# A change to a kernel

A Trainium2 kernel in raw Bass. Each change is traced through the code before it is run; then its result is given, and at the end why.

## The inputs

The reference program's inputs, by name, type and shape:

~~~text
x: float32 [64, 32, 256]
ctx_1024: float32 [64, 257, 256]
mask_BxS2_bf1: bool [64, 257]
L0_xattn_ln_x_g: float32 [256]
L0_xattn_ln_x_b: float32 [256]
L0_xattn_ln_l_g: float32 [256]
L0_xattn_ln_l_b: float32 [256]
L0_xattn_qn_g: float32 [64]
L0_xattn_kn_g: float32 [64]
L0_xattn_Wq: float32 [256, 1024]
L0_xattn_Wkv: float32 [256, 2048]
L0_xattn_Wout: float32 [1024, 256]
L0_xattn_bout: float32 [256]
L0_attn_Wq: float32 [256, 256]
L0_attn_Wk: float32 [256, 256]
L0_attn_Wv: float32 [256, 256]
L0_attn_Wo: float32 [256, 256]
L0_attn_qn_w: float32 [16]
L0_attn_kn_w: float32 [16]
L0_ffn_gate_w: float32 [256, 64]
L0_ffn_shared_gate_w: float32 [256, 1]
L0_ffn_shared_gate_up_w: float32 [256, 1024]
L0_ffn_shared_down_w: float32 [512, 256]
L0_ffn_expert_gate_up_w: float32 [64, 256, 256]
L0_ffn_expert_down_w: float32 [64, 128, 256]
L1_xattn_wq: float32 [256, 16, 64]
L1_xattn_wk: float32 [256, 16, 64]
L1_xattn_wv: float32 [256, 16, 64]
L1_xattn_wo: float32 [16, 64, 256]
L1_xattn_bo: float32 [256]
L1_attn_c_attn_w: float32 [768, 256]
L1_attn_c_attn_b: float32 [768]
L1_attn_q2l_w: float32 [32, 16]
L1_attn_q2l_b: float32 [32]
L1_attn_kv2l_w: float32 [32, 16]
L1_attn_kv2l_b: float32 [32]
L1_attn_l2o_w: float32 [16, 32]
L1_attn_l2o_b: float32 [16]
L1_attn_wqk_w: float32 [32, 32]
L1_attn_wqk_b: float32 [32]
L1_attn_cproj_w: float32 [256, 256]
L1_attn_cproj_b: float32 [256]
L1_ffn_weight: float32 [256, 256]
L1_ffn_aux_weight1: float32 [256, 256]
L1_ffn_aux_weight2: float32 [256, 256]
L1_ffn_bias: float32 [256]
~~~

## The kernel

This version passes the check below. Parts that the changes do not touch are left out, as marked.

~~~python
from collections import namedtuple
from contextlib import ExitStack, contextmanager
import numpy as np
import concourse.bass as bass
from concourse import mybir
F32 = mybir.dt.float32
BF16 = mybir.dt.bfloat16
U32 = mybir.dt.uint32
F32R = mybir.dt.float32r
U8 = mybir.dt.uint8
ALU = mybir.AluOpType
ACT = mybir.ActivationFunctionType
AX = mybir.AxisListType
P = 128
B, S, D = 64, 32, 256
NT = B * S // P
BT = P // S
FC = D // P
H, DH = 16, 64
INNER = H * DH
# ... lines 21 to 28 left out
LN_EPS = 1e-5
# ... lines 30 to 36 left out
class Kit:
    def __init__(self, nc, ctx, dram):
# ... lines 39 to 41 left out
        self.X = ctx.enter_context(nc.sbuf_tensor("residual", [P, NT, D], F32))
        self.ident = ctx.enter_context(nc.sbuf_tensor("ident", [P, P], F32))
        self.ident16 = ctx.enter_context(nc.sbuf_tensor("ident16", [P, P], BF16))
        self.neg_half = ctx.enter_context(nc.sbuf_tensor("neg_half", [P, 2 * H], F32))
# ... lines 46 to 67 left out
    def sems(self, stage, names):
        return named({n: self.semaphore(f"{stage}_{n}") for n in names.split()})
# ... lines 70 to 73 left out
def hold(engine, sem, value, passed):
    engine.wait_ge(sem, value)
    engine.sem_inc(passed, 1)
def row_stats(nc, dve, rows, stats, mean_var, stats_done, aggr_done, base=0):
# ... lines 78 to 82 left out
def inv_root(nc, pool, neg_half, out, value, scale, shift, op, done_scaled, n_scaled, done):
    nc.gpsimd.tensor_scalar(out, value, scale, shift, ALU.mult, op).then_inc(done_scaled, 1)
    pool.wait_ge(done_scaled, n_scaled)
    nc.gpsimd.tensor_tensor(out, out, neg_half, ALU.pow).then_inc(done, 1)
class Norm:
    def __init__(self, kit, stage, stack):
        self.kit, self.nc = kit, kit.nc
# ... lines 90 to 103 left out
    def ready(self, dve, count=1):
        dve.wait_ge(self.s.rstd, count)
    def rows(self, out, n, rstd=None):
        rstd = self.m.rstd[:, bass.ds(n, 1)] if rstd is None else rstd
# ... lines 108 to 128 left out
        self.kit, self.weights = kit, weights
# ... lines 130 to 151 left out
def keyed_vector(front, dve):
    kit, nc, m, s, wk = front.kit, front.kit.nc, front.m, front.s, front.weights.mk
    RB, KEYS, ROWS, NK = front.RB, front.KEYS, front.ROWS, front.NK
    rows_bank, norm_bank, key_bank, raw_in = front.rows_bank, front.norm_bank, front.key_bank, front.raw_in
    def norm_stats(n, k, loads):
        if isinstance(n, int):
            past(dve, s.aggr, n * KF)
        dve.wait_ge(raw_in[k], loads * 16)
        for c in range(KF):
            nc.vector.bn_stats(m.stats[:, c, :], m.raw[:, k, c, :]).then_inc(s.stats, 1)
        hold(dve, s.stats, (n + 1) * KF, s.passed_dve)
        for c in range(KF):
            nc.vector.bn_aggr(m.mv[:, k, c, :], m.stats[:, c, :]).then_inc(s.aggr, 1)
    def norm_rows(n, k, b):
        dve.wait_ge(s.rstd, n + 1)
        if not isinstance(n, int) or n >= RB:
            dve.wait_ge(s.rT_ps, n + (1 - RB))
            dve.wait_ge(s.r_lo, n + (1 - RB))
        for c in range(KF):
            nc.vector.scalar_tensor_tensor(m.rows[:, b, c, :], m.raw[:, k, c, :], m.mv[:, k, c, 0:1], wk.g_x[:],
                                           ALU.subtract, ALU.mult).then_inc(s.cent, 1)
        dve.wait_ge(s.cent, (n + 1) * KF)
        for c in range(KF):
            nc.vector.scalar_tensor_tensor(m.rows[:, b, c, :], m.rows[:, b, c, :], m.rstd[:, k, c:c + 1], wk.b_x[:],
                                           ALU.mult, ALU.add).then_inc(s.rows, 1)
# ... lines 177 to 190 left out
    return named(dict(norm_stats=norm_stats, norm_rows=norm_rows, rows_low=rows_low, keys=keys, key_sums=key_sums))
def keyed_pool(front, pool):
    kit, nc, m, s, wk = front.kit, front.kit.nc, front.m, front.s, front.weights.mk
    RB, KEYS, ROWS, NK = front.RB, front.KEYS, front.ROWS, front.NK
    rows_bank, norm_bank, key_bank, raw_in = front.rows_bank, front.norm_bank, front.key_bank, front.raw_in
    def rstd(n, k):
        hold(pool, s.aggr, (n + 1) * KF, s.passed_pool)
        inv_root(nc, pool, kit.neg_half[:, 0:KF], m.rstd[:, k, :], m.mv[:, k, :, 1], 1.0, LN_EPS, ALU.add, s.eps, n + 1, s.rstd)
# ... lines 199 to 209 left out
    return named(dict(rstd=rstd, key_norms=key_norms, last_key=last_key))
def keyed_scalar(front, act):
    kit, nc, m, s, wk = front.kit, front.kit.nc, front.m, front.s, front.weights.mk
# ... lines 213 to 237 left out
def keyed_tensor(front, pe):
    kit, nc, m, s, wk = front.kit, front.kit.nc, front.m, front.s, front.weights.mk
# ... lines 240 to 283 left out
    def norms_T(n):
        pe.wait_ge(s.rk3, n * 4 + 4)
        pe.wait_ge(s.sums, n + 1)
        for t in range(KF):
            mm = nc.tensor.matmul(norm_bank[:, t * P:(t + 1) * P], m.rk3[:, t, :], kit.ident16[:], start=True, stop=True)
        mm.then_inc(s.rkT_ps, 1)
    def spread(n):
        pe.wait_ge(s.rkT, n + 1)
        for e in range(2):
            for i in range(2):
                rows = slice(DH * i, DH * i + S)
# ... lines 295 to 298 left out
def latent_queries(kit, cross, front, ahead):
    nc, d = kit.nc, kit.dram
    X = kit.X
    XP = 4
# ... lines 303 to 309 stand in the diff
            g_l=([P, D], F32), b_l=([P, D], F32), g_x=([B, D], F32), b_x=([B, D], F32), gain=([P, 4], F32),
            wq=([P, FC, INNER], F32), wk=([P, FC, INNER], F32), cent=([P, 2, D], F32), ln=([P, 2, D], F32), hi=([P, 2, D], F32R), lo=([P, 2, D], F32R),
            lnT=([P, 2, FC, P], F32), ksq=([P, INNER], F32), qsq=([P, INNER], F32), q=([P, 2, INNER], F32), key=([P, 2, INNER], F32),
            ssk=([P, 2, H], F32), ssq=([P, 2, H], F32), rq=([P, 2, H], F32), rk=([P, 2, H], F32),
            qT=([P, 2, BT, NP_, S], F32), kT=([P, 2, BT, NP_, S], F32), last=([B, D], F32), mvl=([B, 1, 2], F32), rl=([B, 1], F32),
# ... lines 315 to 321 stand in the diff
        ln_stored, qT_stored, kT_stored = kit.pair("lat", "ln_stored"), kit.pair("lat", "qT_stored"), kit.pair("lat", "kT_stored")
        def past(engine, sem, value):
            if not isinstance(value, int) or value > 0:
                engine.wait_ge(sem, value)
        with nc.Block(no_gpsimd_drain=True) as block:
            @block.sync
            def _(sp):
                x_tiles = d.x.rearrange("(t p) d -> p t d", p=P)
                def rows(i):
                    part = slice(i * NT // XP, (i + 1) * NT // XP)
# ... lines 332 to 339 stand in the diff
                        sp.dma_start(m.gain[half * DH:(half + 1) * DH, i:i + 1], g.unsqueeze(1)).then_inc(s.w_in, 16)
                rows(1)
                sp.dma_start(m.wk[:], d.Wkv[:, 0:INNER].rearrange("(f p) n -> p f n", p=P)).then_inc(s.wk_in, 16)
                for i in range(2, XP):
                    rows(i)
                sp.dma_start(m.last[:], d.ctx[:, CTX - 1, :]).then_inc(s.last_in, 16)
                for sb, src in ((m.g_x, d.ln_x_g), (m.b_x, d.ln_x_b)):
                    sp.dma_start(sb[:], src.partition_broadcast(B)).then_inc(s.last_in, 16)
# ... lines 348 to 350 left out
                sp.dma_start(m.valid[:], d.mask).then_inc(s.valid_in, 16)
                for u in range(NT // 2):
                    for k in range(2):
                        n = u * 2 + k
                        sp.wait_ge(s.hi, n + 1)
                        sp.dma_start(d.lat_hi[n], m.hi[:, k, :].bitcast(F32)).then_inc(ln_stored[k], 16)
                        sp.wait_ge(s.lo, n + 1)
                        sp.dma_start(d.lat_lo[n], m.lo[:, k, :].bitcast(F32)).then_inc(ln_stored[k], 16)
# ... lines 359 to 361 left out
                        sp.wait_ge(s.kT, (n + 1) * 2)
                        sp.dma_start(d.kT0[:, bass.ts(n, BT)], m.kT[:, k]).then_inc(kT_stored[k], 16)
                sp.wait_ge(s.last_hi, 2)
                sp.wait_ge(s.last3, 1)
                sp.dma_start(d.last_parts, m.last3[:].bitcast(F32)).then_inc(s.last_out, 16)
# ... lines 367 to 374 left out
                sp.wait_ge(fs.set, 4)
# ... lines 376 to 380 left out
            def _(dve):
                f = keyed_vector(front, dve)
                nc.vector.memset(kit.neg_half[:], -0.5).then_inc(s.half, 1)
                nc.vector.memset(m.mask[:], 0.0).then_inc(s.set, 1)
                def moments(tiles):
                    for t in tiles:
                        dve.wait_ge(x_in[t * XP // NT], 16)
                        nc.vector.bn_stats(m.stats[:, t, :], X[:, t, :]).then_inc(s.stats, 1)
                    for t in tiles:
                        dve.wait_ge(s.stats, t + 1)
                        nc.vector.bn_aggr(m.mv[:, t, :], m.stats[:, t, :]).then_inc(s.aggr, 1)
                def variances(tiles, count):
                    part = slice(tiles.start, tiles.stop)
                    dve.wait_ge(s.r1, count)
                    nc.vector.tensor_tensor(m.var2[:, part], m.r1[:, part], m.r1[:, part], ALU.mult).then_inc(s.r1sq, 1)
                    dve.wait_ge(s.r1sq, count)
                    nc.vector.tensor_tensor(m.var2[:, part], m.var2[:, part], m.mv[:, part, 1], ALU.mult).then_inc(s.var2, 1)
                def roots(tiles, count):
                    part = slice(tiles.start, tiles.stop)
                    dve.wait_ge(s.r2, count)
                    nc.vector.tensor_tensor(m.r[:, part], m.r1[:, part], m.r2[:, part], ALU.mult).then_inc(s.r, 1)
# ... lines 402 to 412 stand in the diff
                    dve.sem_inc(kT_stored[k], 16)
                def normed(n, k):
                    nc.vector.scalar_tensor_tensor(m.cent[:, k, :], X[:, n, :], m.mv[:, n, 0:1], m.g_l[:], ALU.subtract, ALU.mult).then_inc(s.cent, 1)
                    dve.wait_ge(s.cent, n + 1)
                    if not isinstance(n, int) or n >= 2:
                        dve.wait_ge(s.lnT_ps, n + (-1))
                        dve.wait_ge(s.lo, n + (-1))
                    nc.vector.scalar_tensor_tensor(m.ln[:, k, :], m.cent[:, k, :], m.r[:, bass.ds(n, 1)], m.b_l[:], ALU.mult, ALU.add).then_inc(s.ln_ready, 1)
# ... lines 421 to 429 stand in the diff
                def queries(n, k):
                    dve.wait_ge(s.rq, n + 1)
                    dve.wait_ge(s.q_copied, n + 1)
                    scaled(m.q[:, k, :], m.rq[:, k, :], s.qh)
                def keys(n, k):
                    dve.wait_ge(s.rk, n + 1)
                    dve.wait_ge(s.k_copied, n + 1)
                    scaled(m.key[:, k, :], m.rk[:, k, :], s.kh)
                def queries_T(n, k, stores):
                    dve.wait_ge(qT_stored[k], stores * 16)
                    dve.wait_ge(s.qT_ps, n * 2 + 1)
                    nc.vector.tensor_scalar(m.qT[:, k, :, 0:HP, :], kit.psum(6).rearrange("p (a b t) -> p b a t", a=HP, b=BT), m.gain[:, 2:3], None, ALU.mult).then_inc(s.qT_low, 1)
                def biased(n):
                    return nc.vector.tensor_tensor(X[:, n, :], X[:, n, :], cross.m.bo[:], ALU.add)
                def step(n):
                    k = n % 2
                    query_sums(n + 1, 1 - k)
                    keys(n, k)
# ... lines 448 to 502 stand in the diff
                queries_T(n, 0, u + 1)
                f.norm_stats(2, 0, 2)
                f.rows_low(0, 0)
                key_sums(n + 1, 1)
                queries(n + 1, 1)
                for t in range(n - 2, n + 2):
                    added = biased(t)
# ... lines 510 to 513 left out
                f.norm_stats(3, 1, 2)
# ... lines 515 to 528 left out
            def _(pool):
                f = keyed_pool(front, pool)
                nc.gpsimd.memset(fm.one[:], 1.0).then_inc(fs.set, 1)
                nc.gpsimd.memset(fm.tails[:].bitcast(F32), 0.0).then_inc(fs.set, 1)
                nc.gpsimd.memset(fm.rk3[:], 0.0).then_inc(fs.set, 1)
                nc.gpsimd.memset(fm.rkb[:], 1.0).then_inc(fs.set, 1)
                def first_roots(tiles, calls):
                    part = slice(tiles.start, tiles.stop)
                    hold(pool, s.aggr, tiles.stop, s.passed)
                    inv_root(nc, pool, kit.neg_half[:, 0:len(tiles)], m.r1[:, part], m.mv[:, part, 1], 1.0, LN_EPS, ALU.add, s.eps, calls + 1, s.r1)
                def second_roots(tiles, calls, count):
                    part = slice(tiles.start, tiles.stop)
                    hold(pool, s.var2, count, s.passed)
                    inv_root(nc, pool, kit.neg_half[:, 0:len(tiles)], m.r2[:, part], m.var2[:, part], 1.0, LN_EPS, ALU.add, s.eps, calls + 1, s.r2)
                pool.wait_ge(s.half, 1)
# ... lines 544 to 553 stand in the diff
                def step(n):
                    inverse_norms(n + 1, 1 - n % 2)
                    low(n + 2, n % 2, n // 2 + 2)
# ... lines 557 to 585 stand in the diff
                f.last_key(0, 0)
                f.last_key(1, 1)
                f.rstd(2, 0)
                f.rstd(3, 1)
                f.key_norms(0)
            @block.scalar
            def _(act):
                f = keyed_scalar(front, act)
                def rows_T(n, k):
                    act.wait_ge(s.lnT_ps, n + 1)
                    nc.scalar.copy(m.lnT[:, k].rearrange("p f t -> p (f t)"), kit.psum(0)[:, 0:FC * P]).then_inc(s.lnT, 1)
                def high(n, k, stores):
                    act.wait_ge(s.ln_ready, n + 1)
                    act.wait_ge(ln_stored[k], stores * 32)
                    nc.scalar.copy(m.hi[:, k, :], m.ln[:, k, :]).then_inc(s.hi, 1)
# ... lines 601 to 607 left out
                def key_squares(n, k):
                    act.wait_ge(s.k_ps, n + 1)
                    past(act, s.kss, n)
                    nc.scalar.activation(m.ksq[:], kit.bank[1][:].rearrange("p a t -> p (a t)"), ACT.Square).then_inc(s.k_sq, 1)
                    if not isinstance(n, int) or n >= 2:
                        act.wait_ge(s.kT_ps, n * 2 + (-2))
                    nc.scalar.copy(m.key[:, k, :], kit.bank[1][:].rearrange("p a t -> p (a t)")).then_inc(s.k_copied, 1)
                def queries_T(n, k, stores):
                    act.wait_ge(qT_stored[k], stores * 16)
                    act.wait_ge(s.qT_ps, n * 2 + 2)
                    nc.scalar.activation(m.qT[:, k, :, HP:NP_, :], kit.psum(7).rearrange("p (a b t) -> p b a t", a=HP, b=BT), ACT.Identity, scale=m.gain[:, 2:3]).then_inc(s.qT_high, 1)
                def keys_T(n, k, stores):
                    act.wait_ge(kT_stored[k], stores * 16)
                    for i, bank in enumerate((1, 6)):
                        act.wait_ge(s.kT_ps, n * 2 + (i + 1))
                        nc.scalar.copy(m.kT[:, k, :, i * HP:(i + 1) * HP, :], kit.psum(bank).rearrange("p (a b t) -> p b a t", a=HP, b=BT)).then_inc(s.kT, 1)
                def last_rows():
                    act.wait_ge(s.lastn, 1)
                    for i in range(2):
                        nc.scalar.copy(m.last3[:, i, :], m.lastn[:]).then_inc(s.last_hi, 1)
                    act.wait_ge(s.lastT_ps, 1)
                    nc.scalar.copy(m.lastT[:], kit.psum(0)[:, 0:FC * B].rearrange("p (f t) -> p f t", f=FC)).then_inc(s.lastT, 1)
                def last_squares():
                    act.wait_ge(s.kl_ps, 1)
                    act.wait_ge(s.split, 2)
                    nc.scalar.activation(m.high[0:B, 0, :], kit.bank[2][0:B].rearrange("p a t -> p (a t)"), ACT.Square).then_inc(s.kl_sq, 1)
                    nc.scalar.copy(m.high[0:B, 1, :], kit.bank[2][0:B].rearrange("p a t -> p (a t)")).then_inc(s.kl_copied, 1)
                high(0, 0, 1)
                rows_T(0, 0)
                ahead(act)
                high(1, 1, 1)
                rows_T(1, 1)
                query_squares(0, 0)
                key_squares(0, 0)
                def step(n):
                    k, u = n % 2, n // 2
                    query_squares(n + 1, 1 - k)
# ... lines 645 to 655 stand in the diff
                act.wait_ge(fs.cent, 2 * KF)
                front.raw(act, 2, 0)
                front.raw(act, 3, 1)
                query_squares(NT - 1, 1)
                key_squares(NT - 1, 1)
# ... lines 661 to 671 left out
                act.wait_ge(fs.cent, 3 * KF)
# ... lines 673 to 676 left out
                f.key_sums(1)
                f.norms_T(0)
                act.wait_ge(fs.set, 4)
                f.spread(0)
# ... lines 681 to 688 stand in the diff
                    for f in range(FC):
                        mm = nc.tensor.transpose(kit.psum(0)[:, f * P:(f + 1) * P], m.ln[:, k, f * P:(f + 1) * P], kit.ident[:])
                    mm.then_inc(s.lnT_ps, 1)
                def product(lhsT, rows, bank, w, done):
                    for half in range(2):
                        for f in range(FC):
                            mm = nc.tensor.matmul(kit.psum(bank + half)[0:rows, :], lhsT[:, f, :], w[:, f, half * 512:(half + 1) * 512], start=(f == 0), stop=(f == FC - 1))
                    mm.then_inc(done, 1)
                def queries(n, k):
                    pe.wait_ge(s.lnT, n + 1)
                    past(pe, s.q_copied, n)
                    product(m.lnT[:, k], P, 4, m.wq, s.q_ps)
                def keys(n, k):
                    past(pe, s.k_copied, n)
                    product(m.lnT[:, k], P, 2, m.wk, s.k_ps)
                def columns(rows, bank, size, done):
                    for a in range(HP):
                        mm = nc.tensor.transpose(kit.psum(bank)[:, a * size:(a + 1) * size], rows[:, a * P:(a + 1) * P], kit.ident[0:size, 0:size])
                    mm.then_inc(done, 1)
                def queries_T(n, k):
                    pe.wait_ge(s.qh, n + 1)
                    past(pe, s.kT, n * 2)
# ... lines 711 to 713 left out
                def keys_T(n, k):
                    pe.wait_ge(s.kh, n + 1)
                    columns(m.key[:, k, 0:HP * P], 1, P, s.kT_ps)
                    pe.wait_ge(s.qT_low, n + 1)
# ... lines 718 to 755 stand in the diff
                for n in range(NT - 2):
                    step(n)
                queries(NT - 1, 1)
# ... lines 759 to 764 stand in the diff
                keys_T(NT - 2, 0)
                pe.wait_ge(s.k_copied, NT)
                f.keys(0, 0, 0, early_banks)
                f.keys(0, 0, 1, early_banks)
# ... lines 769 to 775 left out
                pe.wait_ge(s.kT, NT * 2)
# ... lines 777 to 785 left out
                pe.wait_ge(fs.kT, 2 * front.KEYS)
                f.spread(0)
class CrossWeights:
    def __init__(self, kit, stack, stage, keyed):
        self.kit, self.keyed = kit, keyed
        self.m = kit.buffers(stack, wv=([P, FC, INNER], F32), wo=([P, NP_, D], F32), bo=([P, D], F32))
        if keyed:
            self.mk = kit.buffers(stack, wk_hi=([P, FC, INNER], F32R), wk_lo=([P, FC, INNER], F32R), sel=([P, 2, P], BF16),
                                  g_x=([P, D], F32), b_x=([P, D], F32), heads=([P, 2, S], F32))
            self.loaded, self.count = kit.semaphore(f"{stage}_loaded"), 16 * 6
        else:
            self.mp = kit.buffers(stack, wkT=([P, NP_, D], F32))
            self.first, self.first_count = kit.semaphore(f"{stage}_first"), 16 * 2
            self.loaded, self.count = kit.semaphore(f"{stage}_loaded"), 16 * 2
# ... lines 800 to 814 left out
def cross_keyed(kit, stage, weights, front, plain, after):
    nc, d = kit.nc, kit.dram
    X, wm, wk = kit.X, weights.m, weights.mk
# ... lines 818 to 1111 left out
def cross_plain(kit, stage, kept, weights, plain, norm, turning, after):
    nc, d = kit.nc, kit.dram
    X, wm, wkT = kit.X, weights.m, weights.mp.wkT
# ... lines 1115 to 1117 left out
    with kit.memory() as st:
# ... lines 1119 to 1149 left out
        with nc.Block(no_gpsimd_drain=True) as block:
# ... lines 1151 to 1169 left out
            def _(dve):
# ... lines 1171 to 1216 left out
                def step(g, j, n, inside, more):
                    if inside:
                        maxima(n + 1, 0)
                        if more and j == 6:
                            queries_T(turn(g + 1), 2, ALL)
                        probs_low(n)
                        softmax(n + 1)
                        if g == 0 and j in (0, 3):
                            total(GN + j // 3)
                        if g == 0 and j in (1, 3):
                            added(GN + j // 3)
                        if more and j == 4:
                            normed_rows(g + 1, turn(g + 1), ALL)
                    elif more:
                        queries_T(turn(g + 1), 4, ALL)
                        queries(g + 1)
                        probs_low(n)
                        maxima(n + 1, 0)
                        softmax(n + 1)
                    else:
                        probs_low(n)
                def last(g):
# ... lines 1239 to 1307 left out
                def step(g, j, n, inside, more):
                    if n + 2 < B:
                        differences(n + 2)
                    if more and j == 4:
                        inverse(g + 1, turn(g + 1), ALL)
                    if more and j == 5:
                        bias(g + 1)
                    if g > 0 and j == 1:
                        after.root(pool, (g - 1) * GN, GN, g - 1)
                    ahead(g, j)
                    if n + 2 < B:
                        parts(n + 2)
# ... lines 1320 to 1336 left out
            def _(act):
# ... lines 1338 to 1365 left out
                def step(g, j, n, inside, more):
                    if inside:
                        if more and j == 5:
                            rows_T(turn(g + 1), ALL)
                        if more and j == 6:
                            queries_T(turn(g + 1), 1, ALL)
                        probs_high(n)
                        exps(n + 1, 0)
                        exps(n + 1, 1)
                        mixed(n, j)
                    elif more:
                        queries_T(turn(g + 1), 3, ALL)
                        queries(g + 1)
                        probs_high(n)
                        exps(n + 1, 0)
                        mixed(n, j)
                        exps(n + 1, 1)
                    else:
                        probs_high(n)
                        mixed(n, j)
                def last(g):
# ... lines 1387 to 1500 left out
                def step(g, j, n, inside, more):
                    if inside:
                        scores(n + 1, 0)
                        if more and j == 5:
                            rows_T(g + 1, ALL, n)
                        if more and j == 6:
                            queries_T(turn(g + 1), 1, ALL, n)
                            queries_T(turn(g + 1), 2, ALL, n)
                        probs_T(n)
                        scores(n + 1, 1)
                        if j == 0:
                            past(pe, s.x_add, g * GN)
                        if more and j == 5:
                            pe.wait_ge(s.xlT, turn(g + 1) + 1)
                        if more and j == 6:
                            pe.wait_ge(s.q_act, turn(g + 1) * 2 + 1)
                            pe.wait_ge(s.q_dve, turn(g + 1) * 2 + 1)
                        mix(n)
                    elif more:
                        queries_T(turn(g + 1), 3, ALL, n)
                        queries_T(turn(g + 1), 4, ALL, n)
                        queries(g + 1)
                        probs_T(n)
                        scores(n + 1, 0)
                        mix(n)
                        scores(n + 1, 1)
                    else:
                        probs_T(n)
                        mix(n)
# ... lines 1530 to 1543 left out
class PlainWeights:
    rotary = False
    def __init__(self, kit, stack, later, queries_in):
        self.kit, self.flat = kit, kit.buffers(later, flat=([P, FC * 4 * D], F32)).flat
        gain = kit.buffers(stack, gain=([P, 2], F32)).gain
# ... lines 1549 to 1551 left out
        self.zeroed, self.loaded, self.count = kit.semaphore("plain_zeroed"), kit.semaphore("plain_loaded"), 16 * (4 + 2 * BT)
# ... lines 1553 to 1564 left out
class RotaryWeights:
    rotary = True
    def __init__(self, kit, stack):
        self.kit = kit
# ... lines 1569 to 1571 left out
        self.zeroed, self.loaded, self.count = kit.semaphore("rotary_zeroed"), kit.semaphore("rotary_loaded"), 16 * (5 + 8)
# ... lines 1573 to 1577 left out
        for src, dst in ((d.cprojT.rearrange("(f p) n -> p f n", p=P), m.wo[:]), (d.cprojb.partition_broadcast(P), m.bo[:]),
                         (d.cos, m.cos[:]), (d.sin, m.sin[:]), (d.causal, m.causal[:])):
# ... lines 1580 to 1584 left out
class RotaryProducts:
    def __init__(self, kit, stack, weights):
        self.kit, self.out = kit, weights
# ... lines 1588 to 1591 left out
        self.count = 16 * 11
# ... lines 1593 to 1595 left out
        for src, dst in ((d.kvb.unsqueeze(1), m.kvb[:]), (d.kv2l.unsqueeze(1).to_broadcast([32, 8, 16]), m.kvr[:]), (d.l2oT.unsqueeze(1).to_broadcast([32, 8, 16]), m.lor[:]),
                         (d.blk, m.blk[:]), (d.cw.rearrange("(c p) n -> p c n", p=P), m.cw[:])):
            engine.dma_start(dst, src).then_inc(s.loaded, 16)
        for i, src in enumerate((d.q2lT, d.kv2lT)):
            engine.dma_start(m.rep[:, i], src.unsqueeze(0).to_broadcast([8, 16, 32])).then_inc(s.loaded, 16)
        for src, dst in ((d.cb, m.cb[:]), (d.q2lb.partition_broadcast(P), m.qlb[:]), (d.kvb.partition_broadcast(P), m.klb[:]), (d.l2ob.partition_broadcast(P), m.lob[:])):
            engine.dma_start(dst, src).then_inc(s.loaded, 16)
    def take(self, dve):
        nc, kit, m, s, w = self.kit.nc, self.kit, self.m, self.s, self.out.m.w
# ... lines 1605 to 1616 left out
        nc, kit, s, w = self.kit.nc, self.kit, self.s, self.out.m.w
# ... lines 1618 to 1622 left out
        nc, kit, m, s = self.kit.nc, self.kit, self.m, self.s
# ... lines 1624 to 1630 left out
    def high(self, act):
# ... lines 1632 to 1653 left out
        nc, kit, m, s = self.kit.nc, self.kit, self.m, self.s
# ... lines 1655 to 1676 left out
def self_attention(kit, stage, weights, norm, ahead, extra, after):
    nc = kit.nc
    X = kit.X
    rotary, wm = weights.rotary, weights.m
    LS = S ** -0.5
    EV = D // H
# ... lines 1683 to 1685 left out
    with kit.stage() as st:
# ... lines 1687 to 1689 left out
        if rotary:
            r = kit.buffers(st, one=([P, P], BF16), causal=([P, HC, S], BF16),
                            lat=([P, 2 * H, S], F32), turn=([P, 2 * H, S], F32), qrT=([P, 512], F32), qb=([P, 1], F32))
# ... lines 1693 to 1709 left out
        with nc.Block(no_gpsimd_drain=True) as block:
# ... lines 1711 to 1769 left out
                def step(n, has):
                    if n == -4:
                        constants()
                    if has(1):
                        shifted(n + 1)
                    if has(-1):
                        add(n - 1)
                    if has(1):
                        softmax(n + 1)
                    if has(6):
                        if n + 6 == NT - GN:
                            norm.ready(dve, NG)
                        rows(n + 6)
                    if has(3):
                        queries_keys(n + 3)
                    if has(4):
                        if rotary:
                            cosines(n + 4)
                        else:
                            key_sums(n + 4)
                    if n == -2:
                        for t in range(NT - GN, NT):
                            norm.tile(dve, t)
# ... lines 1793 to 1801 left out
            def _(pool):
                def inner(n):
                    if rotary:
                        pool.wait_ge(s.lat, n * 2 + 2)
                        past(pool, s.qk, n)
                        lat, turn = (x[:].rearrange("p h (i e) -> p h i e", e=2) for x in (r.lat, r.turn))
# ... lines 1808 to 1816 left out
                def step(n, has):
                    if rotary and has(2):
                        bias(n + 2)
                    if has(4):
                        inner(n + 4)
                    if n == 0:
                        norm.root(pool, NT - GN, GN, NG - 1)
                    if has(-2) and n % GN == 1:
                        after.root(pool, n - 3, GN, (n - 3) // GN)
# ... lines 1826 to 1837 left out
            def _(act):
# ... lines 1839 to 1856 left out
                def values(n):
# ... lines 1858 to 1861 left out
                    src = kit.psum(1)[:, D:2 * D].rearrange("p (a i e) -> p a i e", i=2, e=EV)
# ... lines 1863 to 1892 left out
                def step(n, has):
                    if has(2):
                        queries_T(n + 2)
                    if has(1):
                        exps(n + 1)
                    if has(2):
                        keys_T(n + 2)
                    if has(5):
                        rows_T(n + 5)
                    if has(0):
                        mix_T(n)
                    if rotary and has(2):
                        latent_T(n + 2)
                    if has(4):
                        values(n + 4)
                        inner(n + 4)
                    if extra is not None and n == -4:
                        extra.first_copy(act)
                    if extra is not None and n == -3:
                        extra.second_copy(act)
# ... lines 1913 to 1995 left out
                def step(n, has):
                    if has(1):
                        scores(n + 1)
                    if has(2):
                        queries_keys_T(n + 2, has(3))
                    if has(5):
                        rows_T(n + 5)
                    if has(-1):
                        output(n - 1)
                    if has(0):
                        mix(n, has(1))
                    if rotary and has(2):
                        latent_T(n + 2)
                    if has(4):
                        values(n + 4)
                        project(n + 4)
                    if extra is not None and n == -4:
                        extra.first_product(pe)
                    if extra is not None and n == -3:
                        extra.second_product(pe)
# ... lines 2016 to 2019 left out
class MapWeights:
    def __init__(self, kit, stack):
        self.kit = kit
        self.m = kit.buffers(stack, wT=([P, FC, D], F32), a1T=([P, FC, D], F32), a2=([P, FC, D], F32), b=([P, D], F32), a12=([P, FC, D], F32), w=([P, FC, D], F32))
        self.loaded, self.count = kit.semaphore("map_loaded"), 64
# ... lines 2025 to 2028 left out
        for sb, src in ((m.wT, d.weightT), (m.a1T, d.aux1T), (m.a2, d.aux2)):
# ... lines 2030 to 2048 left out
def tanh_map(kit, weights, norm):
    nc, d = kit.nc, kit.dram
    X = kit.X
# ... lines 2052 to 2129 left out
class MixtureWeights:
    def __init__(self, kit, stack):
        self.kit = kit
        self.m = kit.buffers(stack, wg=([P, FC, E_ + 1], F32), sgu=([P, FC, 2 * IS], F32), sd=([P, IS // P, D], F32), before=([P, P], F32),
                             rank=([P, NT], F32), first=([P, E_], F32), anti=([P, P], F32))
        self.loaded, self.count = kit.semaphore("moe_loaded"), 112
    def load(self, engine):
        m, d = self.m, self.kit.dram
        for sb, src in ((m.wg, d.gates_w), (m.sgu, d.shared_gu), (m.sd, d.shared_down)):
            engine.dma_start(sb[:], src.rearrange("(f p) n -> p f n", p=P)).then_inc(self.loaded, 16)
        for sb, src in ((m.before, d.before), (m.rank, d.rank), (m.first, d.first), (m.anti, d.anti)):
            engine.dma_start(sb[:], src).then_inc(self.loaded, 16)
class ExpertWeights:
    def __init__(self, kit, stack):
        self.kit = kit
        m = kit.buffers(stack, wgu=([P, E_ // 2, FC, 2 * I_], F32), wd=([I_, E_ // 2, D], F32))
        self.wgu, self.wd = m
        self.loaded, self.count = kit.semaphore("experts_early"), 2 * 16 * (E_ // 2)
# ... lines 2148 to 2153 left out
        self.kit = kit
# ... lines 2155 to 2166 left out
def route(kit, weights, norm, kept, early, routed):
    nc, d = kit.nc, kit.dram
    X = kit.X
# ... lines 2170 to 2612 left out
def build(nc, dram):
    d = dram
    with ExitStack() as ctx:
        kit = Kit(nc, ctx, dram)
        with kit.stage() as outer:
# ... lines 2618 to 2620 left out
            with kit.stage() as st:
                plain = PlainWeights(kit, st, outer, queries_in)
                with kit.stage() as inner:
                    kit.last_kT = inner.enter_context(nc.sbuf_tensor("last_kT", [P, NP_, B], F32))
                    cross = CrossWeights(kit, inner, "xa0", True)
# ... lines 2626 to 2631 left out
            with kit.stage() as st:
                turning = RotaryWeights(kit, st)
                with kit.stage() as inner:
                    cross = CrossWeights(kit, inner, "xa1", False)
                    cross_plain(kit, "xa1", kept, cross, plain, norms.lq1, turning, norms.sa1)
                last = MapWeights(kit, st)
                self_attention(kit, "sa1", turning, norms.sa1, last.load, last, norms.map)
                tanh_map(kit, last, norms.map)
def kernel(**inputs):
# ... lines 2641 to 2676 left out
    for i in ("hi", "lo"):
        lat = nc.dram_tensor(f"scratch_lat_{i}", (B * S, D), F32, kind="Internal").ap()
# ... lines 2679 to 2691 left out
~~~

## The check

Each version is built for the chip and then run in the instruction-level simulator with its race detector on. The run must end, and the outputs must be finite and agree with the reference within bounds. A version can fail by a data race, a semaphore race, a deadlock, NaN or inf, wrong values, a read of memory that it has not written, or a refusal by the build. The simulator fills memory that was never written with NaN and refuses most reads of bytes that still belong to an earlier tile.

## Change 1, to the kernel above

~~~diff
--- before.py
+++ after.py
@@ -303,7 +303,8 @@
     HP = NP_ // 2
     fm, fs = front.m, front.s
     early_banks = [kit.psum(2), kit.psum(3)]
-    FIRST, REST = range(NT // XP), range(NT // XP, NT)
+    FIRST, MIDDLE, LAST = range(NT // XP), range(NT // XP, NT // 2), range(NT // 2, NT)
+    LATER = 4
     with kit.stage() as st:
         m = kit.buffers(
             st, stats=([P, NT + 1, 6], F32), mv=([P, NT, 2], F32), r1=([P, NT], F32), var2=([P, NT], F32), r2=([P, NT], F32), r=([P, NT], F32),
@@ -315,7 +316,7 @@
             lastn=([B, D], F32), lastT=([P, FC, B], F32), ssl=([B, H], F32), rkl=([B, H], F32), last3=([B, 3, D], F32R),
             valid=([B, CTX], U8), mask=([B, KF * P + S + LEFT], BF16), sel=([P, 2, P], F32))
         m = named({**m._asdict(), "high": fm.kT[:, 0].rearrange("p a r -> p (a r)")[:, 0:FC * INNER].rearrange("p (f n) -> p f n", f=FC)})
-        s = kit.sems("lat", "w_in wk_in last_in valid_in half set ident16 stats aggr eps r1 r1sq var2 r2 r gain cent ln_ready hi lo lnT_ps lnT k_ps k_sq k_copied kss "
+        s = kit.sems("lat", "norm_in w_in wk_in last_in valid_in half set ident16 stats aggr eps r1 r1sq var2 r2 r gain cent ln_ready hi lo lnT_ps lnT k_ps k_sq k_copied kss "
                      "q_ps q_sq q_copied qss rq_scaled rq rk_scaled rk qh kh qT_ps qT_low qT_high kT_ps kT last_cent passed lastn last_hi last3 lastT_ps lastT kl_ps kl_sq "
                      "kl_copied kl_ss rkl_scaled rkl klh klT_ps klT masked mask_out last_out sel_in high split")
         x_in = kit.several("lat", "x_in", XP)
@@ -332,8 +333,8 @@
                     sp.dma_start(X[:, part, :], x_tiles[:, part, :]).then_inc(x_in[i], 16)
                 rows(0)
                 for sb, src in ((m.g_l, d.ln_l_g), (m.b_l, d.ln_l_b)):
-                    sp.dma_start(sb[:], src.partition_broadcast(P)).then_inc(s.w_in, 16)
-                sp.dma_start(kit.ident[:], d.ident).then_inc(s.w_in, 16)
+                    sp.dma_start(sb[:], src.partition_broadcast(P)).then_inc(s.norm_in, 16)
+                sp.dma_start(kit.ident[:], d.ident).then_inc(s.norm_in, 16)
                 sp.dma_start(m.wq[:], d.Wq.rearrange("(f p) n -> p f n", p=P)).then_inc(s.w_in, 16)
                 for half in range(2):
                     for i, g in enumerate((d.qn_g, d.kn_g)):
@@ -402,11 +403,8 @@
                     dve.wait_ge(s.r, count)
                 moments(FIRST)
                 variances(FIRST, 1)
-                dve.wait_ge(s.w_in, 128)
-                nc.vector.tensor_copy(kit.ident16[:], kit.ident[:]).then_inc(s.ident16, 1)
-                nc.vector.scalar_tensor_tensor(m.gain[:, 2:3], m.gain[:, 0:1], DH ** -0.5, m.gain[:, 1:2], ALU.mult, ALU.mult).then_inc(s.gain, 1)
                 roots(FIRST, 1)
-                dve.wait_ge(s.gain, 1)
+                dve.wait_ge(s.norm_in, 48)
                 for k in range(2):
                     dve.sem_inc(ln_stored[k], 32)
                     dve.sem_inc(qT_stored[k], 16)
@@ -421,9 +419,13 @@
                 def query_sums(n, k):
                     dve.wait_ge(s.q_sq, n + 1)
                     nc.vector.tensor_reduce(m.ssq[:, k, :], m.qsq[:].rearrange("p (h e) -> p h e", h=H), AX.X, ALU.add).then_inc(s.qss, 1)
+                    dve.wait_ge(s.qss, n + 1)
+                    nc.vector.tensor_scalar(m.rq[:, k, :], m.ssq[:, k, :], 1.0 / DH, 1e-16, ALU.mult, ALU.max).then_inc(s.rq_scaled, 1)
                 def key_sums(n, k):
                     dve.wait_ge(s.k_sq, n + 1)
                     nc.vector.tensor_reduce(m.ssk[:, k, :], m.ksq[:].rearrange("p (h e) -> p h e", h=H), AX.X, ALU.add).then_inc(s.kss, 1)
+                    dve.wait_ge(s.kss, n + 1)
+                    nc.vector.tensor_scalar(m.rk[:, k, :], m.ssk[:, k, :], 1.0 / DH, 1e-16, ALU.mult, ALU.max).then_inc(s.rk_scaled, 1)
                 def scaled(rows, inverse, done):
                     nc.vector.tensor_tensor(rows.rearrange("p (h e) -> p h e", h=H), rows.rearrange("p (h e) -> p h e", h=H),
                                             inverse.unsqueeze(2).to_broadcast([rows.shape[0], H, DH]), ALU.mult).then_inc(done, 1)
@@ -448,55 +450,68 @@
                     queries_T(n, k, n // 2 + 1)
                     key_sums(n + 1, 1 - k)
                     if n == 1:
-                        roots(REST, 2)
+                        roots(MIDDLE, 2)
+                    if n == 5:
+                        roots(LAST, 3)
                     if n + 3 < NT:
                         normed(n + 3, 1 - k)
                     queries(n + 1, 1 - k)
-                    if n >= 2:
-                        biased(n - 2)
+                    if 6 <= n < 12:
+                        biased(2 * n - 12)
+                        biased(2 * n - 11)
                 normed(0, 0)
                 normed(1, 1)
-                moments(REST)
+                dve.wait_ge(s.w_in, 80)
+                nc.vector.tensor_copy(kit.ident16[:], kit.ident[:]).then_inc(s.ident16, 1)
+                nc.vector.scalar_tensor_tensor(m.gain[:, 2:3], m.gain[:, 0:1], DH ** -0.5, m.gain[:, 1:2], ALU.mult, ALU.mult).then_inc(s.gain, 1)
+                moments(MIDDLE)
                 normed(2, 0)
                 query_sums(0, 0)
                 key_sums(0, 0)
+                dve.wait_ge(s.gain, 1)
                 queries(0, 0)
                 step(0)
-                variances(REST, 2)
+                variances(MIDDLE, 2)
+                step(1)
+                moments(LAST)
+                f.norm_stats(0, 0, 1)
+                step(2)
+                variances(LAST, 3)
                 dve.wait_ge(s.last_in, 48)
                 row_stats(nc, dve, [m.last[:]], m.stats[0:B, NT:NT + 1, :], m.mvl, s.stats, s.aggr, NT)
-                f.norm_stats(0, 0, 1)
-                step(1)
+                step(3)
                 f.norm_stats(1, 1, 1)
+                step(4)
+                step(5)
                 dve.wait_ge(s.wk_in, 16)
                 nc.vector.tensor_scalar(m.high.bitcast(U32), m.wk[:].bitcast(U32), HIGH, None, ALU.bitwise_and).then_inc(s.high, 1)
+                dve.wait_ge(cross.loaded, cross.count)
+                step(6)
                 dve.wait_ge(s.high, 1)
                 nc.vector.tensor_copy(cross.mk.wk_hi[:], m.high).then_inc(s.split, 1)
-                dve.wait_ge(cross.loaded, cross.count)
-                step(2)
+                nc.vector.scalar_tensor_tensor(m.lastn[:], m.last[:], m.mvl[:, 0, 0:1], m.g_x[:], ALU.subtract, ALU.mult).then_inc(s.last_cent, 1)
+                dve.wait_ge(s.last_cent, 1)
+                dve.wait_ge(s.r2, 4)
+                nc.vector.scalar_tensor_tensor(m.lastn[:], m.lastn[:], m.rl[:, 0:1], m.b_x[:], ALU.mult, ALU.add).then_inc(s.lastn, 1)
+                step(7)
                 nc.vector.tensor_tensor(cross.mk.wk_lo[:], m.wk[:], m.high, ALU.subtract).then_inc(s.split, 1)
+                step(8)
+                dve.wait_ge(s.kl_sq, 1)
+                nc.vector.tensor_reduce(m.ssl[:], m.high[0:B, 0, :].rearrange("p (h e) -> p h e", h=H), AX.X, ALU.add).then_inc(s.kl_ss, 1)
                 dve.wait_ge(s.sel_in, 16)
                 nc.vector.tensor_copy(cross.mk.sel[:], m.sel[:]).then_inc(s.split, 1)
-                nc.vector.scalar_tensor_tensor(m.lastn[:], m.last[:], m.mvl[:, 0, 0:1], m.g_x[:], ALU.subtract, ALU.mult).then_inc(s.last_cent, 1)
-                dve.wait_ge(s.last_cent, 1)
-                dve.wait_ge(s.r2, 3)
-                nc.vector.scalar_tensor_tensor(m.lastn[:], m.lastn[:], m.rl[:, 0:1], m.b_x[:], ALU.mult, ALU.add).then_inc(s.lastn, 1)
-                step(3)
-                f.norm_rows(0, 0, 0)
-                step(4)
-                dve.wait_ge(s.kl_sq, 1)
-                nc.vector.tensor_reduce(m.ssl[:], m.high[0:B, 0, :].rearrange("p (h e) -> p h e", h=H), AX.X, ALU.add).then_inc(s.kl_ss, 1)
-                step(5)
+                step(9)
                 dve.wait_ge(s.rkl, 1)
                 dve.wait_ge(s.kl_copied, 1)
                 scaled(m.high[0:B, 1, :], m.rkl[:], s.klh)
-                step(6)
+                step(10)
                 dve.wait_ge(s.klT_ps, 1)
                 nc.vector.tensor_copy(kit.last_kT[:].rearrange("p a b -> p (a b)"), kit.psum(1)).then_inc(s.klT, 1)
-                step(7)
+                f.norm_rows(0, 0, 0)
+                step(11)
                 f.norm_rows(1, 1, 1)
-                for n in range(8, NT - 2):
-                    step(n)
+                step(12)
+                step(13)
                 n, u = NT - 2, NT // 2 - 1
                 keys(n, 0)
                 query_sums(n + 1, 1)
@@ -544,10 +559,10 @@
                 first_roots(FIRST, 0)
                 second_roots(FIRST, 1, 1)
                 def inverse_norms(n, k):
-                    hold(pool, s.qss, n + 1, s.passed)
-                    inv_root(nc, pool, kit.neg_half[:, 0:H], m.rq[:, k, :], m.ssq[:, k, :], 1.0 / DH, 1e-16, ALU.max, s.rq_scaled, n + 1, s.rq)
-                    hold(pool, s.kss, n + 1, s.passed)
-                    inv_root(nc, pool, kit.neg_half[:, 0:H], m.rk[:, k, :], m.ssk[:, k, :], 1.0 / DH, 1e-16, ALU.max, s.rk_scaled, n + 1, s.rk)
+                    pool.wait_ge(s.rq_scaled, n + 1)
+                    nc.gpsimd.tensor_tensor(m.rq[:, k, :], m.rq[:, k, :], kit.neg_half[:, 0:H], ALU.pow).then_inc(s.rq, 1)
+                    pool.wait_ge(s.rk_scaled, n + 1)
+                    nc.gpsimd.tensor_tensor(m.rk[:, k, :], m.rk[:, k, :], kit.neg_half[:, 0:H], ALU.pow).then_inc(s.rk, 1)
                 def low(n, k, stores):
                     hold(pool, s.hi, n + 1, s.passed)
                     nc.gpsimd.tensor_tensor(m.lo[:, k, :], m.ln[:, k, :], m.hi[:, k, :].bitcast(F32), ALU.subtract).then_inc(s.lo, 1)
@@ -557,29 +572,34 @@
                 low(0, 0, 1)
                 low(1, 1, 1)
                 inverse_norms(0, 0)
-                first_roots(REST, 2)
+                first_roots(MIDDLE, 2)
                 inverse_norms(1, 1)
-                second_roots(REST, 3, 2)
+                second_roots(MIDDLE, 3, 2)
                 low(2, 0, 2)
                 step(1)
+                first_roots(LAST, 4)
+                step(2)
+                second_roots(LAST, 5, 3)
+                f.rstd(0, 0)
+                step(3)
                 hold(pool, s.aggr, NT + 1, s.passed)
-                inv_root(nc, pool, kit.neg_half[0:B, 0:1], m.rl[:], m.mvl[:, :, 1], 1.0, LN_EPS, ALU.add, s.eps, 5, s.r2)
-                f.rstd(0, 0)
-                step(2)
+                inv_root(nc, pool, kit.neg_half[0:B, 0:1], m.rl[:], m.mvl[:, :, 1], 1.0, LN_EPS, ALU.add, s.eps, 7, s.r2)
+                step(4)
                 f.rstd(1, 1)
-                step(3)
-                step(4)
-                hold(pool, s.kl_ss, 1, s.passed)
-                inv_root(nc, pool, kit.neg_half[0:B, 0:H], m.rkl[:], m.ssl[:], 1.0 / DH, 1e-16, ALU.max, s.rkl_scaled, 1, s.rkl)
                 step(5)
-                hold(pool, s.last_hi, 1, s.passed)
-                nc.gpsimd.tensor_tensor(m.last3[:, 2, :], m.lastn[:], m.last3[:, 0, :].bitcast(F32), ALU.subtract).then_inc(s.last3, 1)
-                step(6)
                 pool.wait_ge(s.set, 1)
                 hold(pool, s.valid_in, 16, s.passed)
                 for at, rows in ((0, slice(0, KF * P)), (KF * P + S, slice(KF * P, CTX))):
                     nc.gpsimd.tensor_scalar(m.mask[:, at:at + rows.stop - rows.start], m.valid[:, rows], 1.0, MASKED, ALU.subtract, ALU.mult).then_inc(s.masked, 1)
-                for n in range(7, NT - 2):
+                step(6)
+                step(7)
+                step(8)
+                hold(pool, s.kl_ss, 1, s.passed)
+                inv_root(nc, pool, kit.neg_half[0:B, 0:H], m.rkl[:], m.ssl[:], 1.0 / DH, 1e-16, ALU.max, s.rkl_scaled, 1, s.rkl)
+                step(9)
+                hold(pool, s.last_hi, 1, s.passed)
+                nc.gpsimd.tensor_tensor(m.last3[:, 2, :], m.lastn[:], m.last3[:, 0, :].bitcast(F32), ALU.subtract).then_inc(s.last3, 1)
+                for n in range(10, NT - 2):
                     step(n)
                 inverse_norms(NT - 1, 1)
                 hold(pool, s.klT, 1, s.passed)
@@ -645,11 +665,11 @@
                     high(n + 2, k, u + 2)
                     rows_T(n + 2, k)
                     key_squares(n + 1, 1 - k)
-                    if n == 4:
+                    if n == 4 + LATER:
                         last_squares()
                     queries_T(n, k, u + 1)
                     keys_T(n, k, u + 1)
-                    if n == 3:
+                    if n == 3 + LATER:
                         last_rows()
                 for n in range(NT - 2):
                     step(n)
@@ -681,8 +701,7 @@
             @block.tensor
             def _(pe):
                 f = keyed_tensor(front, pe)
-                pe.wait_ge(s.w_in, 128)
-                pe.wait_ge(s.ident16, 1)
+                pe.wait_ge(s.norm_in, 48)
                 def rows_T(n, k):
                     pe.wait_ge(s.ln_ready, n + 1)
                     past(pe, s.lnT, n)
@@ -718,38 +737,39 @@
                     columns(m.key[:, k, HP * P:INNER], 6, P, s.kT_ps)
                 def last_rows_T():
                     pe.wait_ge(s.lastn, 1)
-                    pe.wait_ge(s.lnT, 6)
+                    pe.wait_ge(s.lnT, 6 + LATER)
                     for part in range(FC):
                         mm = nc.tensor.transpose(kit.psum(0)[:, part * B:(part + 1) * B], m.lastn[:, part * P:(part + 1) * P], kit.ident[0:B, 0:B])
                     mm.then_inc(s.lastT_ps, 1)
                 def last_keys_T():
                     pe.wait_ge(s.klh, 1)
-                    pe.wait_ge(s.kT, 7 * 2)
+                    pe.wait_ge(s.kT, (7 + LATER) * 2)
                     for a in range(NP_):
                         mm = nc.tensor.transpose(kit.psum(1)[:, a * B:(a + 1) * B], m.high[0:B, 1, a * P:(a + 1) * P], kit.ident[0:B, 0:B])
                     mm.then_inc(s.klT_ps, 1)
                 def step(n):
                     k = n % 2
-                    if n == 5:
+                    if n == 5 + LATER:
                         pe.wait_ge(s.kl_copied, 1)
                     queries(n + 1, 1 - k)
-                    if n == 4:
+                    if n == 4 + LATER:
                         pe.wait_ge(s.lastT, 1)
                     rows_T(n + 2, k)
                     keys(n + 1, 1 - k)
-                    if n == 4:
+                    if n == 4 + LATER:
                         pe.wait_ge(s.q_copied, n + 2)
                         product(m.lastT, B, 4, m.wk, s.kl_ps)
                     queries_T(n, k)
-                    if n == 7:
+                    if n == 7 + LATER:
                         pe.wait_ge(s.klT, 1)
                     keys_T(n, k)
-                    if n == 3:
+                    if n == 3 + LATER:
                         last_rows_T()
-                    if n == 6:
+                    if n == 6 + LATER:
                         last_keys_T()
                 rows_T(0, 0)
                 rows_T(1, 1)
+                pe.wait_ge(s.w_in, 80)
                 queries(0, 0)
                 pe.wait_ge(s.wk_in, 16)
                 keys(0, 0)
@@ -759,6 +779,7 @@
                 keys(NT - 1, 1)
                 pe.wait_ge(cross.loaded, cross.count)
                 pe.wait_ge(s.split, 3)
+                pe.wait_ge(s.ident16, 1)
                 pe.wait_ge(s.q_copied, NT)
                 f.rows_T(0, 0)
                 queries_T(NT - 2, 0)
~~~

### Trace

1. Hunks in order.
 - Ranges: `REST` (4..15) becomes `MIDDLE` (4..7) and `LAST` (8..15); `LATER = 4`.
 - New semaphore `norm_in`, taken by the DMAs of `g_l`, `b_l`, `ident`; `w_in` keeps `wq` and four gains.
 - Vector: `ident16` and `gain` move after `normed(1, 1)`; the `sem_inc` on the stored pairs follows a wait on `norm_in`.
 - Vector: `query_sums`/`key_sums` also write `rq`/`rk`; steps and side work are reordered; `biased` runs two tiles per step.
 - Pool: `inverse_norms` keeps only the power; roots come in three batches; the last-row work shifts.
 - Scalar and tensor: the last-row work moves four steps; the tensor waits on `w_in` and `ident16` move.

2. DMA counts. Three transfers give `norm_in` 48; `wq` plus 2 × 2 gains give `w_in` 80. The vector engine waits for 48 before `normed(0, 0)` reads `g_l`, `b_l`, and for 80 before the gain. The tensor queue waits for 48 before a transpose uses `ident` and for 80 before `queries(0, 0)` reads `wq`. The Trainium skill's DMA page says only the full increment means landed data; both values are full totals.

3. Can the scalar engine read `m.gain[:, 2:3]` too early? Its `queries_T` waits on `qT_stored[k]`, and that increment used to follow `dve.wait_ge(s.gain, 1)`. It now precedes the gain. The other wait is `qT_ps` ≥ 2 at n = 0. The tensor engine's `queries_T(0)` waits `qh` ≥ 1, which comes from vector `queries(0, 0)`, and `dve.wait_ge(s.gain, 1)` stands directly before that call. The path gain → `qh` → `qT_ps` → scalar read orders it. The vector engine's own reader is behind the same wait.

4. `ident16`: its printed reader is `norms_T`, in the tensor tail. `pe.wait_ge(s.ident16, 1)` now precedes `f.rows_T(0, 0)`; every printed transpose before it uses `kit.ident`. Ordered.

5. Moved scaling. `query_sums(n)` waits `qss` ≥ n + 1 before reading `ssq`, which covers the read-after-write that the skill's vector page warns about on one engine. The pool waits `rq_scaled` ≥ n + 1, applies the power in place, and increments `rq`; `queries` waits `rq` ≥ n + 1. Overwrites: `query_sums(n + 1)` in step n rewrites the slot read by `queries(n - 1)` in step n - 2. Step n - 1 waited `qT_ps` ≥ 2(n - 1) + 1, which needs `qh` ≥ n, so that read is complete. For `rk`, `key_sums(n + 1)` follows the `qT_ps` ≥ 2n + 1 wait; `keys_T(n - 1)` comes earlier on the tensor queue and waited `kh` ≥ n. The pool's `neg_half` still lies behind `pool.wait_ge(s.half, 1)`. Multiply then max is an ordinary vector operation on SBUF.

6. Root counts. `eps`: FIRST 1, 2; MIDDLE 3, 4; LAST 5, 6; last row 7. `r1` reaches 1, 2, 3; `r2` 1, 2, 3, then 4 for `rl`, matching `dve.wait_ge(s.r2, 4)`. `aggr` is waited at 4, 8, 16, 17, matching tile order. `x_in[t * XP // NT]` gives 0 for tiles 0..3, 1 for 4..7, 2 and 3 for the rest. `normed(n + 3)` first needs MIDDLE in step 1 (tile 4) and LAST in step 5 (tile 8); `roots` comes before it in both.

7. Does any root batch lock vector and pool together? MIDDLE: the pool's `first_roots` needs `aggr` 8, already issued. It runs before `inverse_norms(1, 1)`, which step 0 needs for `queries(1)`. `variances(MIDDLE, 2)` follows step 0, then step 1 waits `r2` 2. LAST: the pool waits `aggr` 16 after its step 1; the vector engine issues `moments(LAST)` after its step 1, before step 2 needs `rq` 4. `variances(LAST, 3)` follows vector step 2, when the pool reaches `second_roots(LAST, 5, 3)`. `f.rstd(0, 0)` needs `norm_stats(0)`, issued before step 2. The pool's hold on 17 follows its step 3; `row_stats` precedes vector step 3. `f.rstd(1, 1)` needs `norm_stats(1, 1, 1)`, issued before vector step 4. No cycle.

8. Is `mvl` complete when the `lastn` subtraction reads it without a direct wait? The pool held `aggr` 17 before its step 4, and vector step 4 waits `rq` 6 from that step. The read comes after step 6, so it is ordered.

9. Last row, shifted. `lastn` comes after vector step 6. At step 7 the scalar and tensor engines take it; `lnT` ≥ 10 matches `rows_T(9)`, which used bank 0 before. At step 8 tensor waits `lastT` before reusing bank 0, waits `q_copied` 10, and makes `kl_ps`. Scalar `last_squares` in step 8 needs `kl_ps` and `split` 2; `wk_hi` follows vector step 6 and `wk_lo` step 7, so 2 is reached before `high` is overwritten. `kl_sq` is then consumed after vector step 8, and the pool's `kl_ss` hold comes after its step 8. Tensor step 9 waits `kl_copied` before refilling that bank.

10. Continuing: `klh` after vector step 9 meets `last_keys_T` at step 10, with `kT` ≥ 22 supplied by scalar `keys_T(10)`. Vector copies bank 1 after step 10, and tensor step 11 waits `klT` before `keys_T(11)` writes bank 1. The pool's `last_hi` hold after step 9 is met by scalar step 7. The chain closes without a loop.

11. Coverage. Vector steps 0 to 13 each appear once. The pool's step 0 is spelled out, followed by 1 to 9 and `range(10, 14)`. `biased` covers 0..11 for n = 6..11, the tail 12..15; at n = 11 tile 11 was normalized in step 8. `cross.loaded` is waited before step 6, hence before `bo`, and before `norm_rows(0, 0, 0)` reads `g_x`. Scalar `front.raw(act, 2, 0)` waits `fs.cent` 2 × KF after its loop; the two `norm_rows` calls stand after vector steps 10 and 11. The mask work needs `set` and `valid_in`, queued early.

12. Left-out lines could still name `w_in` 128 or `REST`; nothing printed shows one. The riskiest new access is the scalar read of `gain` after its old guard moved, closed by `dve.wait_ge(s.gain, 1)` before `queries(0, 0)`. The printed lines give no failing order, count or operand, so the forecast is a pass.

Verdict before the run: it passes the check (chance of passing: 86 in 100).

### Result

The version passed the check. It also gave the right result on a Trainium2 chip.

## Why change 1 passed

A near version failed with a data race:

~~~text
RaceCondition: Single-core race (core 0)
READ(bo_75) without proper synchronization with prior op WRITE(bo_75) that updates xa0_loaded to 48, but this READ only waited on xa0_loaded >= 0. The prior op is SDMA packets on HWDGE queue of Activation (qActDynamicHW) engines 0,1,2,3,4,5,6,7,8,9,10,11,12,13,14,15 (#2 on engine 0).
Prior Instruction I-1125 : ACT DMACopy out=[dt.float32@bo_75_set:[[256, 128], [1, 256]]] in=[dt.float32@in_bout_set:[[0, 128], [1, 256]]] queue=qActDynamicHW mode=Copy oob_is_err=True cce_op=AluOpType.bypass single_packet=False ant_dge_precooked=True  update:S[xa0_loaded]+=16
[cut]
~~~

From that version to this one:

~~~diff
--- before.py
+++ after.py
@@ -457,6 +457,7 @@
                         normed(n + 3, 1 - k)
                     queries(n + 1, 1 - k)
-                    if n >= 2:
-                        biased(n - 2)
+                    if 6 <= n < 12:
+                        biased(2 * n - 12)
+                        biased(2 * n - 11)
                 normed(0, 0)
                 normed(1, 1)
@@ -485,6 +486,6 @@
                 dve.wait_ge(s.wk_in, 16)
                 nc.vector.tensor_scalar(m.high.bitcast(U32), m.wk[:].bitcast(U32), HIGH, None, ALU.bitwise_and).then_inc(s.high, 1)
+                dve.wait_ge(cross.loaded, cross.count)
                 step(6)
-                dve.wait_ge(cross.loaded, cross.count)
                 dve.wait_ge(s.high, 1)
                 nc.vector.tensor_copy(cross.mk.wk_hi[:], m.high).then_inc(s.split, 1)
~~~

It holds because `bo` is not read until all its loads are waited for. `biased` adds `cross.m.bo` into `X`. In this version it runs first at n = 6, through `if 6 <= n < 12:`, and `dve.wait_ge(cross.loaded, cross.count)` stands directly before `step(6)`. The count is `16 * 6` = 96, the full total of the six loads.

The near version kept `if n >= 2:` with `biased(n - 2)` and had the wait after `step(6)`. Steps 2 to 6 would then read `bo` with no wait on `xa0_loaded`. The message names that read: `READ(bo_75)` "only waited on xa0_loaded >= 0", against the load that "updates xa0_loaded to 48". The reading instruction is cut off; it is likely `biased(0)` in `step(2)`. Both edits matter by the code: the wait alone would leave steps 2 to 5 unguarded, and the new range alone would leave `step(6)` unguarded (neither half was run).

In the original kernel the same wait stood before `step(2)`, where `biased(0)` first ran.

The deciding rule is in the message: a read must be ordered after the transfer that writes its bytes. The Trainium skill's DMA page adds that the completion semaphore is that order.

The trace in hindsight. The forecast was right. Step 11 decided it: `cross.loaded` "is waited before step 6, hence before `bo`", and tiles 0 to 11 for n = 6 to 11 recount correctly. Step 12 ranked the `gain` read as the riskiest access; the near version's run shows that the read of `bo` could race too when its wait came late, though step 11 had closed it here. Step 3 rests partly on the left-out end of the tensor engine's `queries_T`, step 8 on the left-out body of `row_stats`. The pass settles for the simulated run the doubt in step 12 that an unseen line still names `REST` or waits on `w_in` for 128; the correct chip result is reported separately.

To carry over. When a change delays a load's wait past some steps of a pipeline, list every helper those steps call, find the first trip that reads the loaded buffer, and check that the full-count wait precedes that trip.
